# Start-up and tail scheduling of the GNN kernel: bias-part transfer moved between queues, final running-sum gather placed earlier, ScalarE order in the pipeline fill

A Trainium2 kernel in raw Bass, reviewed for correctness before it was run.

## The reference

~~~python
import numpy as np
import jax
import jax.numpy as jnp
def _softmax(x, axis=-1):
    return jax.nn.softmax(x, axis=axis)
def _gelu(x):
    return jax.nn.gelu(x, approximate=True)
def _silu(x):
    return jax.nn.silu(x)
def _sigmoid(x):
    return jax.nn.sigmoid(x)
def _layernorm(x, axis=-1, eps=1e-05):
    m = jnp.mean(x, axis=axis, keepdims=True)
    v = jnp.var(x, axis=axis, keepdims=True)
    return (x - m) / jnp.sqrt(v + eps)
def _scatter_add(tgt, idx, src, axis=0):
    return tgt.at[idx].add(src)
def _segment_sum(src, seg, n):
    return jax.ops.segment_sum(src, seg, n)
kernel_name = 'mk_gnn_preln_d1_gnn_r32_a22cc9'
def setup_inputs(seed: int=0):
    np.random.seed(seed)
    _w = jnp.asarray
    def _rec_inputs():
        import jax
        import jax.numpy as jnp
        _gk = jax.random.key(seed)
        x = -0.000202 + 1 * jax.random.normal(jax.random.fold_in(_gk, 1), (50000, 128), jnp.float32)
        src = jax.random.randint(jax.random.fold_in(_gk, 2), (25000,), 0, 50000, jnp.int32)
        dst = jnp.minimum((50000 * jax.random.uniform(jax.random.fold_in(_gk, 3), (25000,)) ** 2.0).astype(jnp.int32), 49999)
        _o = jnp.argsort(dst, stable=True)
        src = src[_o]
        dst = dst[_o]
        edge_weight = jax.random.uniform(jax.random.fold_in(_gk, 12), (25000,), jnp.float32, 0.0, 0.999998)
        return (x, src, dst, edge_weight)
    x, src, dst, edge_weight = _rec_inputs()
    def _L0_gnn_setup():
        import jax, jax.numpy as jnp
        import numpy as np
        N, E, H = (50000, 25000, 128)
        LN_EPS = 1e-05
        def layer_norm(x, gamma, beta):
            mu = jnp.mean(x, axis=-1, keepdims=True)
            var = jnp.mean((x - mu) ** 2, axis=-1, keepdims=True)
            return (x - mu) * jax.lax.rsqrt(var + LN_EPS) * gamma + beta
        key = jax.random.key(seed)
        ks = jax.random.split(key, 8)
        sc = 1.0 / np.sqrt(2 * H)
        return {'x': jax.random.normal(ks[0], (N, H), dtype=jnp.float32), 'edge_index': jax.random.randint(ks[1], (2, E), 0, N, dtype=jnp.int64), 'edge_weights': jax.random.uniform(ks[2], (E,), dtype=jnp.float32), 'msg_w': jax.random.normal(ks[3], (2 * H, H), dtype=jnp.float32) * sc, 'msg_b': jnp.zeros((H,), jnp.float32), 'msg_g': jnp.ones((H,), jnp.float32), 'msg_beta': jnp.zeros((H,), jnp.float32), 'upd_w': jax.random.normal(ks[4], (2 * H, H), dtype=jnp.float32) * sc, 'upd_b': jnp.zeros((H,), jnp.float32), 'upd_g': jnp.ones((H,), jnp.float32), 'upd_beta': jnp.zeros((H,), jnp.float32), 'gate_w': jax.random.normal(ks[5], (H, 1), dtype=jnp.float32) / np.sqrt(H), 'gate_b': jnp.zeros((1,), jnp.float32)}
    _L0_gnn_all = _L0_gnn_setup()
    _L0_gnn_in = {k: v for k, v in _L0_gnn_all.items() if k in ('msg_w', 'msg_b', 'msg_g', 'msg_beta', 'upd_w', 'upd_b', 'upd_g', 'upd_beta', 'gate_w', 'gate_b')}
    del _L0_gnn_all
    return {'x': x, 'src': src, 'dst': dst, 'edge_weight': edge_weight, 'L0_gnn_msg_w': _L0_gnn_in['msg_w'], 'L0_gnn_msg_b': _L0_gnn_in['msg_b'], 'L0_gnn_msg_g': _L0_gnn_in['msg_g'], 'L0_gnn_msg_beta': _L0_gnn_in['msg_beta'], 'L0_gnn_upd_w': _L0_gnn_in['upd_w'], 'L0_gnn_upd_b': _L0_gnn_in['upd_b'], 'L0_gnn_upd_g': _L0_gnn_in['upd_g'], 'L0_gnn_upd_beta': _L0_gnn_in['upd_beta'], 'L0_gnn_gate_w': _L0_gnn_in['gate_w'], 'L0_gnn_gate_b': _L0_gnn_in['gate_b']}
def reference(x, src, dst, edge_weight, L0_gnn_msg_w, L0_gnn_msg_b, L0_gnn_msg_g, L0_gnn_msg_beta, L0_gnn_upd_w, L0_gnn_upd_b, L0_gnn_upd_g, L0_gnn_upd_beta, L0_gnn_gate_w, L0_gnn_gate_b):
    import jax
    import jax.numpy as jnp
    def _L0_gnn_ref(x, edge_index, edge_weights, msg_w, msg_b, msg_g, msg_beta, upd_w, upd_b, upd_g, upd_beta, gate_w, gate_b):
        import jax, jax.numpy as jnp
        import numpy as np
        N, E, H = (50000, 25000, 128)
        LN_EPS = 1e-05
        def layer_norm(x, gamma, beta):
            mu = jnp.mean(x, axis=-1, keepdims=True)
            var = jnp.mean((x - mu) ** 2, axis=-1, keepdims=True)
            return (x - mu) * jax.lax.rsqrt(var + LN_EPS) * gamma + beta
        num_nodes = x.shape[0]
        src, dst = (edge_index[0], edge_index[1])
        em = jnp.concatenate([x[src], x[dst]], axis=-1)
        em = jax.nn.relu(layer_norm(em @ msg_w + msg_b, msg_g, msg_beta))
        em = em * edge_weights[:, None]
        msgs = jax.ops.segment_sum(em, dst, num_segments=num_nodes)
        counts = jax.ops.segment_sum(jnp.ones((src.shape[0], 1), x.dtype), dst, num_segments=num_nodes)
        valid = (counts > 0).astype(x.dtype)
        messages = msgs / (counts + 1e-08) * valid
        gate = jax.nn.sigmoid(x @ gate_w + gate_b)
        combined = jnp.concatenate([x, messages], axis=-1)
        h_new = jax.nn.relu(layer_norm(combined @ upd_w + upd_b, upd_g, upd_beta))
        return gate * h_new + (1.0 - gate) * x
    edge_index = jnp.stack([src, dst])
    h = jnp.maximum(_layernorm(x, axis=-1), 0.0)
    x = x + _L0_gnn_ref(h, edge_index, edge_weight, L0_gnn_msg_w, L0_gnn_msg_b, L0_gnn_msg_g, L0_gnn_msg_beta, L0_gnn_upd_w, L0_gnn_upd_b, L0_gnn_upd_g, L0_gnn_upd_beta, L0_gnn_gate_w, L0_gnn_gate_b)
    return x
_drawn_inputs = setup_inputs
def setup_inputs(seed=0):
    import zlib
    import numpy as np
    out = dict(_drawn_inputs(seed))
    spreads = {'L0_gnn_msg_b': (0.0, 0.659),
     'L0_gnn_msg_g': (1.0, 0.6),
     'L0_gnn_msg_beta': (0.0, 0.8),
     'L0_gnn_upd_b': (0.0, 0.1),
     'L0_gnn_upd_g': (1.0, 0.2),
     'L0_gnn_upd_beta': (0.0, 0.276)}
    factors = {}
    for name, (base, spread) in spreads.items():
        noise = np.random.default_rng([zlib.crc32(name.encode()), seed]).standard_normal(out[name].shape)
        drawn = base * np.exp(spread * noise) if base else spread * noise
        out[name] = jnp.asarray(drawn.astype(out[name].dtype))
    for name, factor in factors.items():
        out[name] = (out[name] * factor).astype(out[name].dtype)
    return out
~~~

## The kernel before

This version passed the check below.

Parts that the change does not touch are left out, as marked.

~~~python
from contextlib import ExitStack
import concourse.bass as bass
from concourse import mybir
N, E, H = 50000, 25000, 128
P = 128
G = 4
NG = -(-N // (P * G))
LAST_BASE = N - P * G
J = 196
EG = J // G
EPAD = P * J
FULL = E // J
REST = E - FULL * J
RING = 32
REFILL = 3
EPS = 1e-5
FAR = float(1 << 20)
NO_NODE = 1 << 17
XS = 8
BORDERS1, VIOLATIONS, FLAG, BORDERS2, MATRICES, INDICES, WEIGHTS = 3, 7, 8, 10, 14, 26, 33
f32, bf16, i32 = mybir.dt.float32, mybir.dt.bfloat16, mybir.dt.int32
u32, u8 = mybir.dt.uint32, mybir.dt.uint8
ALU, ACT, AX = mybir.AluOpType, mybir.ActivationFunctionType, mybir.AxisListType
# ... lines 24 to 46 left out
def run_steps(eng, step, n_groups, skew, lead, un, first=0, beside=None):
# ... lines 48 to 54 left out
    for s in range(stop, n_groups + skew):
        step(Group(s))
        if beside is not None and s >= n_groups:
            beside(Group(s - n_groups))
def live(g, n_groups):
    return g.turn is not None or 0 <= g.at < n_groups
def beyond(g, n):
    return g.turn is not None or g.at >= n
def build(nc, x, src, dst, edge_weight, msg_w, msg_b, msg_g, msg_beta, upd_w, upd_b, upd_g, upd_beta,
          gate_w, gate_b, out):
    ctx = ExitStack()
    nc.disable_value_cache = True
    with ctx:
        def sb(name, shape, dt=f32):
            return ctx.enter_context(nc.sbuf_tensor(name, shape, dt))
        def sem(name):
            return ctx.enter_context(nc.semaphore(name))
        def sem4(name):
            return [sem(f"{name}{i}") for i in range(4)]
        sums_dram = nc.dram_tensor("running_sums", (EPAD, H), f32).ap()
        sorted_dram = nc.dram_tensor("sorted_edges", (EPAD, 4), i32).ap()
# ... lines 76 to 98 left out
        bias_sum = sb("bias_sum", [1, 2])
        bias_b = hrow[0:1, 3, :, :].rearrange("p b h -> p (b h)").bitcast(bf16)[:, 0:3 * (2 * H + 1)].rearrange(
            "p (c h) -> p c h", c=3)
        bias3 = sb("bias3", [3, 2 * H + 1], bf16)
        ones3 = sb("ones3", [3, P], bf16)
        wmean = sb("wmean", [P, 4])
# ... lines 105 to 122 left out
        carry_m = sb("carry_m", [P, P])
        tidx = sb("tidx", [P, 3], i32)
        flag_i = sb("flag_i", [1, 1], i32)
        eps_col = sb("eps_col", [P, 1])
# ... lines 127 to 137 left out
        TAIL_SLOT = EG - RING
        tail_x, tail_h, tail_f, tail_a, tail_o = (
            ring[:, (TAIL_SLOT * 2 * G + k) * H:(TAIL_SLOT * 2 * G + k + 1) * H] for k in range(5))
        keys = ring[:, 0:EPAD]
# ... lines 142 to 147 left out
        pt = ctx.enter_context(nc.psum_tensor("pt", [P, 2, G * H], f32))
        pm = ctx.enter_context(nc.psum_tensor("pm", [P, G, H], f32))
        pa = ctx.enter_context(nc.psum_tensor("pa", [P, G * H], f32))
        py = ctx.enter_context(nc.psum_tensor("py", [P, 2, G, 2 * H], f32))
# ... lines 152 to 157 left out
        s_wready = sem("weights_centred")
        s_b3 = sem("bias_parts_placed")
        s_bsplit = sem("bias_parts_split")
        s_key = sem("sort_keys_loaded")
        s_rank = sem("edges_ranked")
# ... lines 163 to 169 left out
        s_scat = sem4("rows_scattered")
        s_sums = sem4("running_sums_stored")
        s_tx, s_tf, s_to = sem("tail_x_gathered"), sem("tail_sums_gathered"), sem("tail_scattered")
        def stages(kind, names):
            return {n: Steps(sem(f"{kind}_{n}"), per) for n, per in names.items()}
# ... lines 175 to 234 left out
        def logs(act, d, s, k, scale=1.0):
            one_mark(d["ln"], act, s, nc.scalar.activation(lnv[:, s.at % 4, 0:k], mv[:, s.at % 4, 0:k, 1], ACT.Ln,
                                                           bias=eps_col[:, :], scale=scale))
        def rstds(act, d, s, k):
            act.wait_ge(d["ln"].sem, s.times(1, 1))
            one_mark(d["rstd"], act, s, nc.scalar.activation(rs[:, s.at % 4, 0:k], lnv[:, s.at % 4, 0:k], ACT.Exp,
                                                             scale=-0.5))
        def minus_mean(dve, d, g, n, factor=-1.0):
            d["rstd"].after(dve, g.back(-1))
            s4 = (g.at + 1) % 4
            one_mark(d["nb"], dve, g, nc.vector.scalar_tensor_tensor(
                nb[:, s4, 0:n], mv[:, s4, 0:n, 0], factor, rs[:, s4, 0:n], ALU.mult, ALU.mult))
        def h_rows(g, dest, rows, at):
            s4 = (g.at + 1) % 4
            for m in range(rows.shape[1]):
                last = nc.scalar.activation(dest[:, m, :], rows[:, m, :], ACT.Relu, bias=nb[:, s4, at + m:at + m + 1],
                                            scale=rs[:, s4, at + m:at + m + 1])
            return last
        def squares(prod, slot, at, n=G, j=0, scale=float(H) ** -0.5):
            for k in range(n):
                last = nc.scalar.activation(junk[:, j, k, :], prod[:, k, 0:H], ACT.Square, scale=scale,
                                            accum_out=mv[:, slot, at + k, 1:2])
            return last
        def post(act, d, g, slot, at, n=G, scale=float(H) ** -0.5):
            d["upd"].after(act, g)
            squares(py[:, g.at % 2], slot, at, n, 0, scale)
            one_mark(d["post"], act, g, nc.scalar.activation(ge[:, g.at % 2, 0:n], py[:, g.at % 2, 0:n, H], ACT.Exp,
                                                             scale=-1.0))
        def gated_relu(act, d, g, n=G):
            d["beta"].after(act, g)
            for k in range(n):
                last = nc.scalar.activation(t_buf[:, g.at % 4, k, :], t_buf[:, g.at % 4, k, :], ACT.Relu,
                                            scale=gt[:, g.at % 4, k:k + 1])
            one_mark(d["relu"], act, g, last)
        def gain(dve, d, g, which, n=G):
            L, b = d["gain"], g.at % 4
            if which == 0:
                d["post"].after(dve, g)
                L.begin(dve, g)
                L.mark(nc.vector.tensor_scalar(e1[:, b, 0:n], ge[:, g.at % 2, 0:n], 1.0, None, ALU.add))
            elif which == 1:
                L.wait()
                L.mark(nc.vector.reciprocal(gt[:, b, 0:n], e1[:, b, 0:n]))
            else:
                L.wait()
                L.mark(nc.vector.tensor_scalar(omg[:, b, 0:n], gt[:, b, 0:n], -1.0, 1.0, ALU.mult, ALU.add))
        def mix_row(g, k, h, xr, dest):
            return nc.vector.scalar_tensor_tensor(dest[:, k, :], h[:, k, :], omg[:, g.at % 4, k:k + 1], xr[:, k, :],
                                                  ALU.mult, ALU.add)
        def over_rows(v, n=G):
            return v[:, :].unsqueeze(1).to_broadcast([P, n, H])
        def by_std(t, prod, slot, at, row, n=G):
            for k in range(n):
                last = nc.vector.scalar_tensor_tensor(t[:, k, :], prod[:, k, 0:H], rs[:, slot, at + k:at + k + 1],
                                                      row[:, :], ALU.mult, ALU.mult)
            return last
        def beta(dve, d, g, t, by, n=G, name="beta", after="gamma"):
            d[after].after(dve, g)
            one_mark(d[name], dve, g, nc.vector.tensor_tensor(t, t, over_rows(by, n), ALU.add))
        def final(eng, vec, d, g, dest, n=G):
            d["relu"].after(eng, g)
            one_mark(d["final"], eng, g, vec.tensor_tensor(dest, dest, t_buf[:, g.at % 4, 0:n, :], ALU.add))
        block = ctx.enter_context(nc.Block())
        @block.sync
        def _(sp):
            sp.wait_ge(s_memset, 1)
            for dest, a in ((src_i, src), (dst_i, dst), (w_f, edge_weight)):
                sp.dma_start(dest[0:FULL, :], a[0:FULL * J].rearrange("(p j) -> p j", j=J)).then_inc(s_e, 16)
                sp.dma_start(dest[FULL:FULL + 1, 0:REST], a[FULL * J:E].rearrange("(p j) -> p j", p=1)).then_inc(s_e, 16)
            sp.dma_start(w_all[:, 0:2, :], msg_w.rearrange("(a p) h -> p a h", p=P)).then_inc(s_w, 16)
            sp.dma_start(w_all[:, 2:4, :], upd_w.rearrange("(a p) h -> p a h", p=P)).then_inc(s_w, 16)
            sp.dma_start(w_u1[:, H:H + 1], gate_w).then_inc(s_w, 16)
            sp.dma_start(bias[0:1, 0, 0:H], msg_b.rearrange("(a h) -> a h", a=1)).then_inc(s_w, 16)
            sp.dma_start(bias[0:1, 0, H:2 * H], upd_b.rearrange("(a h) -> a h", a=1)).then_inc(s_w, 16)
            sp.dma_start(bias[0:1, 0, 2 * H:2 * H + 1], gate_b.rearrange("(a h) -> a h", a=1)).then_inc(s_w, 16)
            for dest, a in ((g_msg, msg_g), (be_msg, msg_beta), (g_upd, upd_g), (be_upd, upd_beta)):
                sp.dma_start(dest[:, :], a.partition_broadcast(P)).then_inc(s_w, 16)
            sp.wait_ge(s_bsplit, 1)
            sp.dma_start(bias3[:, :], bias_b[0:1, :, :]).then_inc(s_b3, 16)
            def base(g):
                return LAST_BASE if g.turn is None and g.at == NG - 1 else g.times(P * G)
            def rows(t, g):
                b = base(g)
                v = t[b:b + P * G, :] if g.turn is None else t[bass.ds(b, P * G), :]
                return v.rearrange("(p k) h -> p k h", k=G)
            def node_step(s):
                if live(s, NG):
                    if beyond(s, XS):
                        nd["mix"].after(sp, s.back(XS))
                    sp.dma_start(xload[:, s.at % XS], rows(x, s)).then_inc(s_x[s.at % XS], 16)
                g = s.back(XS)
                if live(g, NG):
                    nd["final"].after(sp, g)
                    if g.turn is None and g.at == NG - 1:
                        q = g.back(1)
                        sp.wait_ge(s_st[q.at % 4], q.rounds(16, 16))
                    sp.dma_start(rows(out, g), o[:, g.at % 4]).then_inc(s_st[g.at % 4], 16)
            run_steps(sp, node_step, NG, XS, 9, 8)
            sums_v = sums_dram.rearrange("(p j) h -> p j h", j=J)
            def edge_step(g):
                ed["sum"].after(sp, g)
                c = g.times(G)
                v = sums_v[:, c:c + G, :] if g.turn is None else sums_v[:, bass.ds(c, G), :]
                sp.dma_start(v, acc[:, g.at % 4]).then_inc(s_sums[g.at % 4], 16)
            run_steps(sp, edge_step, EG, 0, 9, 4)
            for i in range(4):
                sp.wait_ge(s_st[i], 16 * len(range(i, NG, 4)))
                sp.wait_ge(s_sums[i], 16 * len(range(i, EG, 4)))
                sp.wait_ge(s_scat[i], 16 * G * len(range(i, EG, 4)))
            sp.wait_ge(s_to, 16)
        @block.gpsimd
        def _(pool):
            nc.gpsimd.memset(ones[:, :], 1.0)
            nc.gpsimd.memset(eps_col[:, :], EPS)
            nc.gpsimd.memset(ones3[:, :], 1.0)
            nc.gpsimd.iota(tidx[:, 2:3], [[0, 1]], base=0, channel_multiplier=J).then_inc(s_const, 1)
            pool.wait_ge(s_const, 1)
            nc.gpsimd.affine_select(out=ident[:, :], in_=ones[:, :], compare_op=ALU.is_equal, fill=0.0, base=0,
                                    pattern=[[1, P]], channel_multiplier=-1)
            nc.gpsimd.affine_select(out=below[:, :], in_=ones[:, :], compare_op=ALU.is_gt, fill=0.0, base=0,
                                    pattern=[[1, P]], channel_multiplier=-1)
            nc.gpsimd.affine_select(out=above[:, :], in_=ones[:, :], compare_op=ALU.is_gt, fill=0.0, base=0,
                                    pattern=[[-1, P]], channel_multiplier=1).then_inc(s_const, 1)
            pool.wait_ge(s_prep, FLAG)
            unordered = pool.value_load(flag_i[0:1, 0:1], min_val=0, max_val=1)
            with pool.If(unordered > 0):
                pool.dma_start(keys_i[:, 0:E], dst.partition_broadcast(P)).then_inc(s_key, 16)
                pool.wait_ge(s_rank, 1)
                last_row = pool.to_reg(EPAD - 1)
                with pool.Fori(0, J) as t:
                    nc.gpsimd.tensor_copy(stage_r[:, :], rank_i[:, bass.ds(t, 1)])
                    nc.gpsimd.tensor_copy(stage_e[:, :], rec[:, bass.ds(t * 4, 4)]).then_inc(s_stage, 1)
                    pool.wait_ge(s_stage, t + 1)
                    pool.reg_alu(last_row, last_row, EPAD - 1, ALU.min)
                    pool.indirect_dma_start(
                        out=sorted_dram, out_offset=bass.IndirectOffsetOnAxis(ap=stage_r[:, 0:1], axis=0),
                        in_=stage_e[:, :], in_offset=None, bounds_check=last_row, oob_is_err=False,
                    ).then_inc(s_row, 16)
                    pool.wait_ge(s_row, t * 16 + 16)
                pool.dma_start(rec[:, :], sorted_dram.rearrange("(p j) c -> p (j c)", j=J)).then_inc(s_back, 16)
                pool.wait_ge(s_back, 16)
            with pool.Else():
                pool.nop()
            pool.wait_ge(s_prep, INDICES)
            if_tail = dict(bounds_check=N - 1, oob_is_err=False)
            def gather(dest, rows, idx, s):
                pool.indirect_dma_start(out=dest, out_offset=None, in_=rows,
                                        in_offset=bass.IndirectOffsetOnAxis(ap=idx, axis=0),
                                        **(if_tail if rows is x else {})).then_inc(s, 16)
            def scatter(rows, idx, s):
                pool.indirect_dma_start(out=out, out_offset=bass.IndirectOffsetOnAxis(ap=idx, axis=0),
                                        in_=rows, in_offset=None, **if_tail).then_inc(s, 16)
            def gather_row(g, n):
                if n == 0 and g >= 4:
                    pool.wait_ge(s_gath[g % 4], 2 * G * 16 * (g // 4))
                c = g * G + n % G
                gather(slot(Group(g), n // G)[:, n % G, :], x, (gidx if n >= G else src_i)[:, c:c + 1], s_gath[g % 4])
            done = 0
            for g in range(NG):
                upto = min(RING * 2 * G, (g + 4) * RING * 2 * G // NG)
                for n in range(done, upto):
                    gather_row(n // (2 * G), n % (2 * G))
                done = upto
                nd["relu_v"].after(pool, Group(g))
                final(pool, nc.gpsimd, nd, Group(g), o[:, g % 4])
            for g in range(4):
                ed["h"].after(pool, Group(g), 1)
                for n in range(G):
                    gather_row(g + RING, n)
            refills = [(g, n) for g in range(RING, EG) for n in range(0 if g >= RING + 4 else G, 2 * G)]
            for i in range(4):
                pool.wait_ge(s_st[i], 16 * len(range(i, NG, 4)))
            refilled = 0
            for g in range(EG):
                final(pool, nc.gpsimd, ed, Group(g), o[:, g % 4])
                pool.wait_ge(ed["final"].sem, g + 1)
                for k in range(G):
                    c = g * G + k
                    scatter(o[:, g % 4, k, :], sidx[:, c:c + 1], s_scat[g % 4])
                upto = min(len(refills), (g + 1) * REFILL)
                for row in refills[refilled:upto]:
                    gather_row(*row)
                refilled = upto
                if g == TAIL_SLOT:
                    gather(tail_x, x, tidx[:, 0:1], s_tx)
            for i in range(4):
                pool.wait_ge(s_sums[i], 16 * len(range(i, EG, 4)))
            gather(tail_f, sums_dram, tidx[:, 2:3], s_tf)
            pool.wait_ge(tl["final"].sem, 1)
            scatter(tail_o, tidx[:, 1:2], s_to)
            pool.wait_ge(s_to, 16)
        @block.vector
        def _(dve):
            prep_n = [0]
            def link(ins):
                prep_n[0] += 1
                ins.then_inc(s_prep, 1)
                dve.wait_ge(s_prep, prep_n[0])
            nc.vector.memset(src_i[:, :], 0)
            nc.vector.memset(dst_i[:, :], NO_NODE)
            nc.vector.memset(w_f[:, :], 0.0).then_inc(s_memset, 1)
            nc.vector.memset(cont[:, :], 0.0)
            nc.vector.memset(mv[:, :, :, :], 1.0)
            link(nc.vector.memset(ones_j, 1.0))
            dve.wait_ge(s_e, 6 * 16)
            dve.wait_ge(s_const, 2)
            def border_columns():
                link(nc.vector.tensor_copy(dst_f, dst_i[:, :]))
                nc.vector.tensor_scalar(dbf, ones[:, :], dst_f[:, 0:1], None, ALU.mult)
                link(nc.vector.tensor_scalar(dbl, ones[:, :], dst_f[:, J - 1:J], None, ALU.mult))
            border_columns()
            assert prep_n[0] == BORDERS1, prep_n
            nc.vector.tensor_tensor(viol[:, 0:J - 1], dst_f[:, 0:J - 1], dst_f[:, 1:J], ALU.is_gt)
            link(nc.vector.memset(viol[:, J - 1:J], 0.0))
            link(nc.vector.reduce_sum(col[:, 0:1], viol, AX.X))
            dve.wait_ge(s_prep_pe, 1)
            link(nc.vector.scalar_tensor_tensor(scr, pm[:, 0, :], dst_f[:, J - 1:J], below[:, :],
                                                ALU.is_lt, ALU.mult, accum_out=col[:, 1:2]))
            link(nc.vector.tensor_tensor(col[:, 2:3], col[:, 0:1], col[:, 1:2], ALU.add))
            assert prep_n[0] == VIOLATIONS, prep_n
            dve.wait_ge(s_prep_pe, 2)
            link(nc.vector.tensor_scalar(flag_i[0:1, 0:1], pm[0:1, 2, 0:1], 1.0, None, ALU.min))
            assert prep_n[0] == FLAG, prep_n
            unordered = dve.value_load(flag_i[0:1, 0:1], min_val=0, max_val=1)
            with dve.If(unordered > 0):
                fall = [0]
                def flink(ins, n=None):
                    fall[0] += 1
                    ins.then_inc(s_fall, 1)
                    dve.wait_ge(s_fall, fall[0] if n is None else n)
                nc.vector.memset(keys[:, E:EPAD], float(NO_NODE))
                nc.vector.memset(rec[:, :], 0)
                dve.wait_ge(s_key, 16)
                flink(nc.vector.tensor_copy(keys[:, 0:E], keys_i[:, 0:E]))
                key_cols = keys[:, :].rearrange("p (q j) -> p q j", j=J)
                half = EPAD // 2
                with dve.Fori(0, J) as t:
                    d = dst_f[:, bass.ds(t, 1)]
                    for m in range(2):
                        nc.vector.tensor_scalar(smaller[:, m * half:(m + 1) * half], keys[:, m * half:(m + 1) * half], d, None,
                                                ALU.is_lt, ALU.add, accum_out=col[:, 4 + m:5 + m])
                    nc.vector.scalar_tensor_tensor(scr, key_cols[:, :, bass.ds(t, 1)].rearrange("p q a -> p (q a)"), d,
                                                   above[:, :], ALU.is_equal, ALU.mult,
                                                   accum_out=col[:, 6:7]).then_inc(s_fall, 1)
                    dve.wait_ge(s_fall, t * 3 + 2)
                    nc.vector.tensor_scalar(key_cols[:, :, bass.ds(t, 1)], key_cols[:, :, bass.ds(t, 1)], 0.5, None,
                                            ALU.subtract)
                    nc.vector.tensor_tensor(col[:, 7:8], col[:, 4:5], col[:, 5:6], ALU.add).then_inc(s_fall, 1)
                    dve.wait_ge(s_fall, t * 3 + 3)
                    nc.vector.tensor_tensor(rank_i[:, bass.ds(t, 1)], col[:, 7:8], col[:, 6:7],
                                            ALU.add).then_inc(s_fall, 1)
                    dve.wait_ge(s_fall, t * 3 + 4)
                rec_v = rec[:, :].rearrange("p (j c) -> p j c", c=4)
                nc.vector.tensor_copy(rec_v[:, :, 0], src_i[:, :])
                nc.vector.tensor_copy(rec_v[:, :, 1], dst_i[:, :])
                nc.vector.tensor_copy(rec_v[:, :, 2].bitcast(f32), w_f[:, :]).then_inc(s_rank, 1)
                dve.wait_ge(s_back, 16)
# ... lines 492 to 535 left out
            nc.vector.tensor_tensor(sidx[:, :], dst_f, ok, ALU.add)
            nc.vector.tensor_tensor(tidx[:, 1:2], dst_f[:, 0:1], col[:, 20:21], ALU.add)
            nc.vector.tensor_copy(tidx[:, 0:1], dst_f[:, 0:1])
            cw_v = cont_wb[:, :].rearrange("p (g a k) -> p g a k", a=2, k=G)
            nc.vector.tensor_copy(cw_v[:, :, 0, :], cont[:, 0:J].rearrange("p (g k) -> p g k", k=G))
            nc.vector.tensor_copy(cw_v[:, :, 1, :], cnt.rearrange("p (g k) -> p g k", k=G))
            nc.vector.scalar_tensor_tensor(tidx[:, 2:3], col[:, 10:11], -1.0, tidx[:, 2:3], ALU.add, ALU.add)
            link(nc.vector.tensor_scalar(gidx[:, :], dst_f, float(N - 1), None, ALU.min))
            assert prep_n[0] == INDICES, prep_n
# ... lines 545 to 555 left out
            nc.vector.tensor_copy(w_u1[:, 0:H], w_all[:, 2, :])
            link(nc.vector.tensor_copy(bias_b[0:1, 0, :], bias[0:1, 0, :]))
            link(nc.vector.tensor_tensor(bias[0:1, 1, :], bias[0:1, 0, :], bias_b[0:1, 0, :], ALU.subtract))
            link(nc.vector.tensor_copy(bias_b[0:1, 1, :], bias[0:1, 1, :]))
            link(nc.vector.tensor_tensor(bias[0:1, 2, :], bias[0:1, 1, :], bias_b[0:1, 1, :], ALU.subtract))
            nc.vector.tensor_copy(bias_b[0:1, 2, :], bias[0:1, 2, :]).then_inc(s_bsplit, 1)
            dve.wait_ge(s_bsplit, 1)
            assert prep_n[0] == WEIGHTS, prep_n
            nc.vector.memset(acc[:, 3, G - 1, :], 0.0).then_inc(s_bsplit, 1)
            dve.wait_ge(s_bsplit, 2)
            def node_step(s):
                g = s.back(4)
# ... lines 568 to 576 left out
                if new:
                    dve.wait_ge(s_x[s.at % XS], s.rounds(16, 16, XS))
                    L = nd["stats"]
# ... lines 580 to 591 left out
                if fin:
                    if beyond(g, 4):
                        dve.wait_ge(s_st[g.at % 4], g.rounds(16))
                    nd["rstd"].after(dve, s)
# ... lines 596 to 608 left out
            def edge_step(s):
# ... lines 610 to 618 left out
                if new:
                    dve.wait_ge(s_gath[s.at % 4], s.rounds(2 * G * 16, 2 * G * 16))
                    at = slot_base(dve, s)
                    L = ed["stats"]
# ... lines 623 to 634 left out
                if live(q, EG):
                    if beyond(q, 4):
                        dve.wait_ge(s_sums[q.at % 4], q.rounds(16))
                    ed["rstd"].after(dve, s)
                    one_mark(ed["gamma_m"], dve, q, by_std(acc[:, q.at % 4], pm, s.at % 4, 2 * G, g_msg))
# ... lines 640 to 642 left out
                if fin:
                    if beyond(g, 4):
                        dve.wait_ge(s_scat[g.at % 4], g.rounds(16 * G))
                    else:
                        dve.wait_ge(s_st[g.at], 16 * len(range(g.at, NG, 4)))
                    ed["gain"].after(dve, g)
                    fat = slot_base(dve, g)
                if summing:
                    ed["msgw"].after(dve, m)
                    before = acc[:, (m.at - 1) % 4, G - 1, :]
                    S = ed["sum"]
                    S.begin(dve, m)
                for k in range(G):
                    if summing:
                        if k:
                            S.wait()
                        S.mark(nc.vector.scalar_tensor_tensor(acc[:, m.at % 4, k, :], before, cw[:, m.at % 4, k:k + 1],
                                                              acc[:, m.at % 4, k, :], ALU.mult, ALU.add))
                        before = acc[:, m.at % 4, k, :]
                    if fin:
                        last = mix_row(g, k, h_dst[:, (g.at + NG) % XS], slot(g, 1, fat), o[:, g.at % 4])
                    if new and k in (0, 2):
                        L.wait()
                        moment(L, s, 2 * G, k // 2)
                if fin:
                    one_mark(ed["mix"], dve, g, last)
                if new:
                    L.wait()
                    moment(L, s, 2 * G, 2)
                if fin:
                    ed["rstd"].after(dve, s)
                    one_mark(ed["gamma"], dve, g, by_std(t_buf[:, g.at % 4], py[:, g.at % 2], s.at % 4, 3 * G, g_upd))
                if live(q, EG):
                    beta(dve, ed, q, acc[:, q.at % 4], be_msg, G, "beta_m", "gamma_m")
                if fin:
                    beta(dve, ed, g, t_buf[:, g.at % 4], be_upd)
                if live(q, EG):
                    weights = cw[:, q.at % 4, G:2 * G]
                    ed["cw"].after(dve, q)
                    ed["beta_m"].after(dve, q)
                    one_mark(ed["msgw"], dve, q, nc.vector.scalar_tensor_tensor(
                        acc[:, q.at % 4], acc[:, q.at % 4], 0.0, weights.unsqueeze(2).to_broadcast([P, G, H]),
                        ALU.max, ALU.mult))
            run_steps(dve, node_step, NG, 5, 9, 8, beside=edge_step)
            run_steps(dve, edge_step, EG, 7, 9, 8, first=5)
            z = Group(0)
            dve.wait_ge(s_tx, 16)
            tx, th = tail_x.unsqueeze(1), tail_h.unsqueeze(1)
            L = tl["stats"]
            L.begin(dve, z)
            L.mark(row_stats(L, z, tx, 0))
            L.wait()
            aggregate(L, z, 1)
            tl["rstd"].after(dve, z)
            one_mark(tl["nb"], dve, z, nc.vector.scalar_tensor_tensor(
                nb[:, 1, 0:1], mv[:, 1, 0:1, 0], -1.0, rs[:, 1, 0:1], ALU.mult, ALU.mult))
            tl["msg"].after(dve, z)
            dve.wait_ge(s_tf, 16)
            one_mark(tl["sum"], dve, z, nc.vector.tensor_tensor(tail_a, pm[:, 0, :], tail_f, ALU.add))
            for k in range(3):
                gain(dve, tl, z, k, 1)
            tl["gain"].after(dve, z)
            one_mark(tl["mix"], dve, z, mix_row(z, 0, th, tx, tail_o.unsqueeze(1)))
            dve.wait_ge(tl["rstd"].sem, 2)
            one_mark(tl["gamma"], dve, z, by_std(t_buf[:, 0], py[:, 0], 2, 0, g_upd, 1))
            beta(dve, tl, z, t_buf[:, 0, 0:1], be_upd, 1)
            final(dve, nc.vector, tl, z, tail_o.unsqueeze(1), 1)
        @block.scalar
        def _(act):
            nc.scalar.preload_act_table_set("natural_log_exp_and_others")
            act.wait_ge(s_prep, WEIGHTS)
            act.wait_ge(s_b3, 16)
            def evacuate(d, g, dest, source, func, stage, flip):
                d[flip].after(act, g)
                one_mark(d[stage], act, g, nc.scalar.activation(dest, source, func))
            def node_step(s):
                if live(s.back(1), NG):
                    nd["stats"].after(act, s.back(1))
                if live(s.back(4), NG):
                    nd["post"].after(act, s.back(4))
                logs(act, nd, s, 2 * G)
                g = s.back(2)
                if live(g, NG):
                    evacuate(nd, g, ht_dst[:, g.at % 4, :], pt[:, g.at % 2, :], ACT.Copy, "ht", "flip")
                rstds(act, nd, s, 2 * G)
                if live(s.back(5), NG):
                    gated_relu(act, nd, s.back(5), G - 1)
                g = s.back(1)
                if live(g, NG):
                    nd["nb"].after(act, g)
                    one_mark(nd["h"], act, g, h_rows(g, hrow[:, g.at % 4], xload[:, g.at % XS], 0))
                if live(s.back(3), NG):
                    post(act, nd, s.back(3), (s.at + 1) % 4, G)
            def edge_step(s):
                if live(s.back(1), EG):
                    ed["stats"].after(act, s.back(1))
                if live(s.back(6), EG):
                    ed["post"].after(act, s.back(6))
                if live(s.back(3), EG):
                    ed["square_m"].after(act, s.back(3))
                logs(act, ed, s, 4 * G, 1.0 / H)
                g = s.back(2)
                if live(g, EG):
                    ed["flip"].after(act, g)
                    nc.scalar.activation(ht_src[:, g.at % 2, :], pt[:, 0, :], ACT.Copy)
                rstds(act, ed, s, 4 * G)
                if live(g, EG):
                    one_mark(ed["ht"], act, g, nc.scalar.activation(ht_dst[:, (g.at + NG) % 4, :], pt[:, 1, :], ACT.Copy))
                if live(s.back(7), EG):
                    gated_relu(act, ed, s.back(7))
                if live(s.back(5), EG):
                    post(act, ed, s.back(5), (s.at + 1) % 4, 3 * G, G, 1.0)
                g = s.back(1)
                if live(g, EG):
                    ed["nb"].after(act, g)
                    at = slot_base(act, g)
                    H_ = ed["h"]
                    H_.begin(act, g)
                    H_.mark(h_rows(g, hrow[:, (g.at + NG) % 4], slot(g, 0, at), 0))
                if live(g, EG):
                    H_.mark(h_rows(g, h_dst[:, (g.at + NG) % XS], slot(g, 1, at), G))
                g = s.back(4)
                if live(g, EG):
                    evacuate(ed, g, at_[:, g.at % 2, :], pa[:, :], ACT.Copy, "at", "aflip")
                if live(s.back(2), EG):
                    ed["msg"].after(act, s.back(2))
                    one_mark(ed["square_m"], act, s.back(2), squares(pm, (s.at + 1) % 4, 2 * G, G, 1, 1.0))
            run_steps(act, node_step, NG, 5, 9, 8, beside=edge_step)
            run_steps(act, edge_step, EG, 7, 9, 8, first=5)
            z = Group(0)
            tl["stats"].after(act, z)
            one_mark(tl["ln"], act, z, nc.scalar.activation(lnv[:, 1, 0:1], mv[:, 1, 0:1, 1], ACT.Ln, bias=eps_col[:, :]))
            tl["ln"].after(act, z)
            one_mark(tl["rstd"], act, z, nc.scalar.activation(rs[:, 1, 0:1], lnv[:, 1, 0:1], ACT.Exp, scale=-0.5))
            tl["nb"].after(act, z)
            one_mark(tl["h"], act, z, h_rows(z, tail_h.unsqueeze(1), tail_x.unsqueeze(1), 0))
            evacuate(tl, z, ht_dst[:, 0, 0:H], pt[:, 0, 0:H], ACT.Copy, "ht", "flip")
            evacuate(tl, z, at_[:, 1, 0:H], pa[:, 0:H], ACT.Copy, "at", "aflip")
            post(act, tl, z, 2, 0, 1)
            tl["post"].after(act, z)
            nc.scalar.activation(lnv[:, 2, 0:1], mv[:, 2, 0:1, 1], ACT.Ln, bias=eps_col[:, :]).then_inc(tl["ln"].sem, 1)
            act.wait_ge(tl["ln"].sem, 2)
            nc.scalar.activation(rs[:, 2, 0:1], lnv[:, 2, 0:1], ACT.Exp, scale=-0.5).then_inc(tl["rstd"].sem, 1)
            gated_relu(act, tl, z, 1)
        @block.tensor
        def _(pe):
            def flip(dest, rows):
                for k in range(rows.shape[1]):
                    last = nc.tensor.transpose(dest[:, k * H:(k + 1) * H], rows[:, k, :], ident[:, :])
                return last
            def put_bias(dest, lo, hi):
                n = dest.shape[1]
                nc.tensor.matmul(dest, ones3[:, :], bias3[:, lo:hi].unsqueeze(1).to_broadcast([3, n, hi - lo]),
                                 start=True, stop=False)
            def spread(dest, column_spread):
# ... lines 798 to 808 left out
            nc.tensor.matmul(pm[:, 2, 1:2], m2, col[:, 10:11], start=True, stop=True).then_inc(s_prep_pe, 1)
            pe.wait_ge(s_b3, 16)
            pe.wait_ge(s_prep, WEIGHTS)
            def node_step(s):
# ... lines 813 to 817 left out
                if live(g, NG):
                    nd["ht"].after(pe, g)
                    if beyond(g, 2):
                        nd["gamma"].after(pe, g.back(2))
                    for k in range(0, G, 2):
# ... lines 823 to 827 left out
            def edge_step(s):
                g = s.back(2)
                if live(g, EG):
                    ed["ht"].after(pe, g)
                    if beyond(g, 1):
                        ed["gamma_m"].after(pe, g.back(1))
                    put_bias(pm[:, :, :], 0, H)
# ... lines 835 to 850 left out
                if live(g, EG):
                    if beyond(g, 2):
                        ed["gamma"].after(pe, g.back(2))
                    else:
# ... lines 855 to 879 left out
INPUTS = ["x", "src", "dst", "edge_weight"] + ["L0_gnn_" + n for n in (
    "msg_w", "msg_b", "msg_g", "msg_beta", "upd_w", "upd_b", "upd_g", "upd_beta", "gate_w", "gate_b")]
def kernel(**inputs):
# ... lines 883 to 887 left out
    for name in INPUTS:
        a = np.ascontiguousarray(inputs[name])
        arrays[f"in_{name}"] = a
        args.append(nc.dram_tensor(f"in_{name}", a.shape, mybir.dt.from_np(a.dtype), kind="ExternalInput").ap())
    out = nc.dram_tensor("out", (N, H), f32, kind="ExternalOutput").ap()
# ... lines 893 to 896 left out
~~~

## The change

The change shortens the start and end of the kernel without altering its arithmetic. ScalarE's queue now issues the transfer of the split bias parts, so SyncE can prefetch node rows while the weights are still being prepared. The gather of the tail's running sums moves into the last edge iterations, where its latency overlaps the remaining finals and scatters. During the first four node steps ScalarE computes the reciprocal deviations before evacuating transposed rows, so VectorE gets them sooner.

~~~diff
--- before.py
+++ after.py
@@ -308,10 +308,8 @@
             sp.dma_start(bias[0:1, 0, H:2 * H], upd_b.rearrange("(a h) -> a h", a=1)).then_inc(s_w, 16)
             sp.dma_start(bias[0:1, 0, 2 * H:2 * H + 1], gate_b.rearrange("(a h) -> a h", a=1)).then_inc(s_w, 16)
             for dest, a in ((g_msg, msg_g), (be_msg, msg_beta), (g_upd, upd_g), (be_upd, upd_beta)):
                 sp.dma_start(dest[:, :], a.partition_broadcast(P)).then_inc(s_w, 16)
-            sp.wait_ge(s_bsplit, 1)
-            sp.dma_start(bias3[:, :], bias_b[0:1, :, :]).then_inc(s_b3, 16)
             def base(g):
                 return LAST_BASE if g.turn is None and g.at == NG - 1 else g.times(P * G)
             def rows(t, g):
                 b = base(g)
@@ -405,8 +403,12 @@
             for i in range(4):
                 pool.wait_ge(s_st[i], 16 * len(range(i, NG, 4)))
             refilled = 0
             for g in range(EG):
+                if g == EG - 2:
+                    for i in range(4):
+                        pool.wait_ge(s_sums[i], 16 * len(range(i, EG, 4)))
+                    gather(tail_f, sums_dram, tidx[:, 2:3], s_tf)
                 final(pool, nc.gpsimd, ed, Group(g), o[:, g % 4])
                 pool.wait_ge(ed["final"].sem, g + 1)
                 for k in range(G):
                     c = g * G + k
@@ -416,11 +418,8 @@
                     gather_row(*row)
                 refilled = upto
                 if g == TAIL_SLOT:
                     gather(tail_x, x, tidx[:, 0:1], s_tx)
-            for i in range(4):
-                pool.wait_ge(s_sums[i], 16 * len(range(i, EG, 4)))
-            gather(tail_f, sums_dram, tidx[:, 2:3], s_tf)
             pool.wait_ge(tl["final"].sem, 1)
             scatter(tail_o, tidx[:, 1:2], s_to)
             pool.wait_ge(s_to, 16)
         @block.vector
@@ -709,8 +708,10 @@
             final(dve, nc.vector, tl, z, tail_o.unsqueeze(1), 1)
         @block.scalar
         def _(act):
             nc.scalar.preload_act_table_set("natural_log_exp_and_others")
+            act.wait_ge(s_bsplit, 1)
+            act.dma_start(bias3[:, :], bias_b[0:1, :, :]).then_inc(s_b3, 16)
             act.wait_ge(s_prep, WEIGHTS)
             act.wait_ge(s_b3, 16)
             def evacuate(d, g, dest, source, func, stage, flip):
                 d[flip].after(act, g)
@@ -720,12 +721,16 @@
                     nd["stats"].after(act, s.back(1))
                 if live(s.back(4), NG):
                     nd["post"].after(act, s.back(4))
                 logs(act, nd, s, 2 * G)
+                filling = not beyond(s, 4)
+                if filling:
+                    rstds(act, nd, s, 2 * G)
                 g = s.back(2)
                 if live(g, NG):
                     evacuate(nd, g, ht_dst[:, g.at % 4, :], pt[:, g.at % 2, :], ACT.Copy, "ht", "flip")
-                rstds(act, nd, s, 2 * G)
+                if not filling:
+                    rstds(act, nd, s, 2 * G)
                 if live(s.back(5), NG):
                     gated_relu(act, nd, s.back(5), G - 1)
                 g = s.back(1)
                 if live(g, NG):
~~~

## The check

The check is the build for the chip, then a run in the instruction-level simulator with its race detector on. The run must end, and the outputs must be finite and agree with the reference within bounds. The ways it can end:

A. it passes
B. a data race: two accesses to the same memory (SBUF, PSUM or DRAM) that nothing orders, a PSUM bank conflict among them
C. a semaphore race: a wait that different increments can meet, or an increment or clear that is not ordered with a wait and can change what the wait sees
D. deadlock or hang: instructions wait on each other for ever, whether the build finds the cycle, the simulator stops, or the run times out
E. NaN or inf turns up in an output or on the way
F. wrong values: finite, but they differ from the reference by more than the check allows
G. a read of memory that was never written or still holds another tile's data, or an access out of bounds
H. the build refuses the kernel: no space, an operand or instruction that the hardware rules do not allow, or a check of the builder such as low-precision accumulation
I. the chip stops the program with an error

## The review, before the run

**Early x loads (highest risk).** SyncE used to pass `sp.wait_ge(s_bsplit, 1)` before its first `xload` write. Now nothing from the preparation after the memsets behind `s_memset` holds it. With `XS = 8`, steps 0 to 7 have no `nd["mix"]` wait, so all eight `xload` slots are filled while VectorE is still preparing.

This is a race if any preparation view (`dst_f`, `viol`, `scr`, `dbf`, `dbl`, `ones_j`, `cnt`, `ok`, `bias`) lies in `xload`. Most of those allocations are in omitted lines.
- The visible aliases are elsewhere: `bias_b` is in `hrow[0:1, 3]`, while `keys` and the tail rows are in `ring`.
- `h_dst` is indexed `(g.at + NG) % XS`, so it probably continues `xload`, but only in the edge phase.
- SBUF is tight: `ring` alone is 32·8·128·4 = 131072 bytes per partition, so some scratch is certainly aliased.
- `ring` has room for much of it. `keys` takes 25088 of 32768 floats, and its first gather waits for `INDICES`.

This place deserves the least trust. It cannot be closed from the visible lines.

**Bias transfer on ScalarE.** The source is written by VectorE, and its last copy increments `s_bsplit`. ScalarE waits for 1, issues the DMA, then waits `s_b3 >= 16`. PE keeps `pe.wait_ge(s_b3, 16)`.
- `hrow` slot 3 is overwritten by ScalarE's `h_rows` for group 3, well after its own `s_b3` wait.
- There is still one DMA and one increment of 16. Per the Trainium skill's "DMA: Bandwidth & Descriptors", the full 16 means that the data has landed, and a plain copy may be issued from ACT.
- VectorE waits for nothing from ScalarE before `s_bsplit`, so there is no cycle.

**Tail gather, deadlock.** `EG` is 49, so GpSimd waits for all `s_sums` at g = 47, before `final(47)`. Group 48 must be summed and stored without that final.
- VectorE normalises q at about `s.back(3)`, sums m at about `s.back(4)` and finishes g at `s.back(6)`. Sum 48 therefore falls in step 52, where fin is group 46.
- That fin waits on `s_scat` for group 42, issued long before. Steps 53 and 54 need scatters 43 and 44.
- GpSimd has already passed `final(46)`, whose relu is in ScalarE step 53. Its beta comes after the sums in VectorE step 52, so sum 48 precedes GpSimd's wait.
- SyncE's store waits only for `ed["sum"]`.
- Refills number 4·4 + 13·8 = 120. At 3 per iteration they are all issued by g = 39, so no source row is withheld.

**Tail gather, memory.** `tail_f` is row 2 of ring slot 17. Group 49 would be that slot's next user and does not exist. Its last readers belong to group 17, already ordered before the existing `tail_x` gather.
- The DRAM read follows the full `s_sums` counts: 13 stores on index 0 and 12 on each other, times 16.
- `s_tf` is still raised once, and VectorE still waits for 16 before reading `tail_f`.
- `tidx[:, 2:3]` is covered by the `INDICES` wait.

**Reordered `rstds`.** `beyond(s, 4)` is true for every in-loop group, so `filling` holds only for the static steps 0 to 3. Evacuation is live from step 2, so only steps 2 and 3 really change order.
- `rstds` waits for `ln` at s + 1, raised just above by `logs`.
- `rs[:, s % 4]` is on its first use, so no earlier reader exists.
- `pt` reuse is ordered by `h`, not by `rstd`: `flip(2)` needs `h(2)` in step 3, after `ht(0)` in step 2. `ht` keeps its own mark.
- No VectorE fin group is live in steps 2 and 3, so the earlier mark releases only `nb`.
- Each step still makes one `rstd` mark, so the loop counts are unchanged.

**Numerics and shapes.** No operand, dtype or formula changes, and every moved DMA keeps its access patterns.

**Chances.** A 72%, B 17%, C 2%, D 3%, E 1%, F 2%, G 2%, H 1%, I 0%.

Forecast: A

## The result

The version failed with a data race.

~~~text
RaceCondition: Single-core race (core 0)
WRITE(work) without proper synchronization with prior op READ(work) which is Pool instruction #745, but this WRITE is only synchronized with Pool instructions through #734.
Prior Instruction I-2754 :  PL TensorTensor wait:S[edge_relu]>=49 out=[dt.float32@work_set:[[7168, 128], [1, 512]]] in=[dt.float32@work_set:[[7168, 128], [1, 512]], dt.float32@work_set+2048:[[7168, 128], [1, 512]]] op=AluOpType.add  update:S[edge_final]++1
Current Instruction I-7416 : DVE TensorScalarPtr wait:S[tail_rstd]>=2 out=[dt.float32@work_set+2048:[[7168, 128], [1, 128]]] in=[dt.float32@py_set:[[2048, 128], [1, 128]], dt.float32@rs_set+32:[[64, 128], [1, 1]], dt.float32@g_upd_set:[[128, 128], [1, 128]]] op0=AluOpType.mult reverse0=False op1=AluOpType.mult reverse1=False apply_transpose=False is_tensor_scalar_addr=False is_scalar_tensor_tensor=True is_tensor_tensor_scan=False negate_second_output=False  update:S[tail_gamma]++1
~~~

## The repair

A later version passed the same check. Against the failing version:

~~~diff
--- before.py
+++ after.py
@@ -696,18 +696,19 @@
             one_mark(tl["nb"], dve, z, nc.vector.scalar_tensor_tensor(
                 nb[:, 1, 0:1], mv[:, 1, 0:1, 0], -1.0, rs[:, 1, 0:1], ALU.mult, ALU.mult))
             tl["msg"].after(dve, z)
             dve.wait_ge(s_tf, 16)
             one_mark(tl["sum"], dve, z, nc.vector.tensor_tensor(tail_a, pm[:, 0, :], tail_f, ALU.add))
             for k in range(3):
                 gain(dve, tl, z, k, 1)
             tl["gain"].after(dve, z)
             one_mark(tl["mix"], dve, z, mix_row(z, 0, th, tx, tail_o.unsqueeze(1)))
+            ed["final"].after(dve, Group(EG - 1))
             dve.wait_ge(tl["rstd"].sem, 2)
             one_mark(tl["gamma"], dve, z, by_std(t_buf[:, 0], py[:, 0], 2, 0, g_upd, 1))
             beta(dve, tl, z, t_buf[:, 0, 0:1], be_upd, 1)
             final(dve, nc.vector, tl, z, tail_o.unsqueeze(1), 1)
         @block.scalar
         def _(act):
             nc.scalar.preload_act_table_set("natural_log_exp_and_others")
             act.wait_ge(s_bsplit, 1)
             act.dma_start(bias3[:, :], bias_b[0:1, :, :]).then_inc(s_b3, 16)
~~~

## Why

**The fault.** The move of `gather(tail_f, sums_dram, tidx[:, 2:3], s_tf)` took away an ordering that was not about `tail_f`. The tail works in `t_buf` slot 0. `EG` is 196 / 4 = 49, so the last edge group is 48, and 48 % 4 = 0. That group's `final` on GpSimd reads the same slot, through `t_buf[:, g.at % 4, 0:n, :]`.

**Before the change.** The gather stood after GpSimd's loop. Its last trip had passed `pool.wait_ge(ed["final"].sem, g + 1)` with g = 48, so 49 finals were complete before the gather was issued. VectorE's `dve.wait_ge(s_tf, 16)` therefore also told VectorE that `final` of group 48 had read slot 0. After it came `by_std(t_buf[:, 0], py[:, 0], 2, 0, g_upd, 1)`.

**After the change.** The gather is issued at the top of trip g == EG - 2 = 47, before that trip's `final`. GpSimd's last wait on finals is then trip 46's, for a count of 47. `s_tf` reaching 16 now vouches for finals 0 to 46 only. Finals 47 and 48 follow the gather.

Group 47 uses slot 3, which the tail does not touch. Group 48 uses slot 0.

**The message.** The prior operation is a Pool TensorTensor add that waits for `S[edge_relu]>=49` and raises `S[edge_final]`. The 49th relu mark belongs to group 48, counting from 0. It reads 512 elements at `work_set+2048`.

The current operation is a VectorE write of 128 elements at the same offset. It waits for `S[tail_rstd]>=2` and raises `S[tail_gamma]`, which identifies the tail's `by_std`. Its one row overlaps row k = 0 of group 48's tile.

The wait on `tl["rstd"]` does not help. ScalarE raises that mark, and no visible ScalarE line waits for a GpSimd `final`. Inside the loop the slot's reuse is covered by `dve.wait_ge(s_scat[g.at % 4], g.rounds(16 * G))`, since each group's scatters follow its `final`. The tail has no such wait.

**The repair.** One line was added: `ed["final"].after(dve, Group(EG - 1))`, between the tail's mix and its gamma. It waits for the mark that the prior instruction in the message raises, so the read is complete before the write starts. This is a cure and not merely a quieter checker.

It also covers the later writes to that slot. `beta` follows on the same engine, and ScalarE's `gated_relu` waits for `beta`. The wait closes no cycle: `final` of group 48 needs that group's relu, whose inputs VectorE produces earlier in code order, and the repaired version ended.

**What is not involved.** The repair leaves alone the bias transfer on ScalarE's queue, the earlier `xload` transfers that this permits, the `filling` order of `rstds` and the gather's new place. The repaired version passed with all of them.

**Not settled.** The omitted lines include the `Steps` helpers and the layout of `work`. That slot 0 of `t_buf` starts at offset 2048 is read from the message. The message does not show whether the overlap would have changed any value in the simulator.

## On a chip

It can do harm on a chip: the Trainium skill's architecture overview calls unsynchronised concurrent access to the same memory a real hazard, and nothing in the failing code holds VectorE's write behind GpSimd's read. If GpSimd lagged, row k = 0 of group 48's `final` could add the tail's values and its scatter could then write wrong rows. The tail's chain through ScalarE starts only after relu 48, so VectorE arrives late and the race may often be won; no run shown settles how often.

## The review in hindsight

The review chose A. The step that went wrong is in "Tail gather, memory": "`s_tf` is still raised once, and VectorE still waits for 16 before reading `tail_f`." It took that wait to protect `tail_f` alone and never asked what else the wait had ordered when the gather stood after the loop.

The needed number was already in the review. Its deadlock paragraph says "GpSimd has already passed `final(46)`", which is how far `s_tf` now vouches.

The visible code would have finished the argument. After `dve.wait_ge(s_tf, 16)`, VectorE writes `t_buf[:, 0]`; `final` reads `t_buf[:, g.at % 4, 0:n, :]`; and 48 % 4 = 0. Looking for any other VectorE wait on group 48's `final` finds none.

The one possible race that the review left open was `xload` aliasing, which it named as the place that deserved the least trust. The repair does not touch that part and the check passed. The deadlock reasoning agreed with the run, which reached the tail's `by_std`.

## What to carry to other kernels

When a producer's DMA or semaphore increment moves earlier, list every access that follows the matching wait on the consumer, not only the buffer the DMA fills. Besides the signalling operation itself, the wait vouches for what the producing engine had waited to see complete before issuing it, and that set can shrink with the move. Code after a loop that reuses a rotating slot must be ordered after that slot's last users on every engine: work out the last index that maps to the slot and find the line that orders each of its accesses.
